# A change to a kernel

A Trainium2 kernel in Tile for eight cores. Each change is traced through the code before it is run; then its result is given, and at the end why.

## The reference

~~~python
import numpy as np
import jax
import jax.numpy as jnp
def _softmax(x, axis=-1):
    return jax.nn.softmax(x, axis=axis)
def _gelu(x):
    return jax.nn.gelu(x, approximate=True)
def _silu(x):
    return jax.nn.silu(x)
def _sigmoid(x):
    return jax.nn.sigmoid(x)
def _layernorm(x, axis=-1, eps=1e-05):
    m = jnp.mean(x, axis=axis, keepdims=True)
    v = jnp.var(x, axis=axis, keepdims=True)
    return (x - m) / jnp.sqrt(v + eps)
def _scatter_add(tgt, idx, src, axis=0):
    return tgt.at[idx].add(src)
def _segment_sum(src, seg, n):
    return jax.ops.segment_sum(src, seg, n)
kernel_name = 'mk_macaron_d1_jaxref_r8_68ff08'
def setup_float32(seed: int=0):
    np.random.seed(seed)
    _w = jnp.asarray
    def _L0_attn_setup():
        import jax, jax.numpy as jnp
        import numpy as np
        D_MODEL = 128
        N_HEADS = 16
        D_K = D_MODEL // N_HEADS
        THETA = 10000.0
        def _rope(x, pos):
            half = D_K // 2
            inv_freq = THETA ** (-jnp.arange(0, half, dtype=jnp.float32) * 2.0 / D_K)
            ang = pos[:, None].astype(jnp.float32) * inv_freq[None, :]
            cos, sin = (jnp.cos(ang), jnp.sin(ang))
            x1, x2 = (x[..., 0::2], x[..., 1::2])
            r1 = x1 * cos - x2 * sin
            r2 = x1 * sin + x2 * cos
            out = jnp.stack([r1, r2], axis=-1).reshape(x.shape)
            return out
        key = jax.random.key(0)
        ks = jax.random.split(key, 5)
        b, s = (4, 256)
        sc = 1.0 / np.sqrt(D_MODEL)
        return {'x': jax.random.normal(ks[0], (b, s, D_MODEL), dtype=jnp.float32), 'Wq': jax.random.normal(ks[1], (D_MODEL, D_MODEL), dtype=jnp.float32) * sc, 'Wk': jax.random.normal(ks[2], (D_MODEL, D_MODEL), dtype=jnp.float32) * sc, 'Wv': jax.random.normal(ks[3], (D_MODEL, D_MODEL), dtype=jnp.float32) * sc, 'Wo': jax.random.normal(ks[4], (D_MODEL, D_MODEL), dtype=jnp.float32) * sc}
    _L0_attn_in = _L0_attn_setup()
    def _L0_ffn_setup():
        import jax, jax.numpy as jnp
        import numpy as np
        B, S, D, F, E = (4, 256, 128, 512, 8)
        LN_EPS = 1e-05
        key = jax.random.key(0)
        ks = jax.random.split(key, 6)
        sc = 0.02
        return {'x': jax.random.normal(ks[0], (B, S, D), dtype=jnp.float32), 'Wr': jax.random.normal(ks[1], (D, E), dtype=jnp.float32) * sc, 'br': jnp.zeros((E,), jnp.float32), 'ln_g': jnp.ones((D,), jnp.float32), 'ln_b': jnp.zeros((D,), jnp.float32), 'W1': jax.random.normal(ks[2], (E, D, F), dtype=jnp.float32) * sc, 'b1': jnp.zeros((E, F), jnp.float32), 'W2': jax.random.normal(ks[3], (E, F, D), dtype=jnp.float32) * sc, 'b2': jnp.zeros((E, D), jnp.float32)}
    _L0_ffn_in = _L0_ffn_setup()
    _d = {'L0_attn_x': _L0_attn_in['x'], 'L0_attn_Wq': _L0_attn_in['Wq'], 'L0_attn_Wk': _L0_attn_in['Wk'], 'L0_attn_Wv': _L0_attn_in['Wv'], 'L0_attn_Wo': _L0_attn_in['Wo'], 'L0_ffn_Wr': _L0_ffn_in['Wr'], 'L0_ffn_br': _L0_ffn_in['br'], 'L0_ffn_ln_g': _L0_ffn_in['ln_g'], 'L0_ffn_ln_b': _L0_ffn_in['ln_b'], 'L0_ffn_W1': _L0_ffn_in['W1'], 'L0_ffn_b1': _L0_ffn_in['b1'], 'L0_ffn_W2': _L0_ffn_in['W2'], 'L0_ffn_b2': _L0_ffn_in['b2']}
    _x0 = _d['L0_attn_x']
    _d['L0_attn_x'] = jax.random.normal(jax.random.fold_in(jax.random.key(0), 1), (4, 1024, 128), dtype=_x0.dtype)
    del _x0
    return _d
def reference_float32(L0_attn_x, L0_attn_Wq, L0_attn_Wk, L0_attn_Wv, L0_attn_Wo, L0_ffn_Wr, L0_ffn_br, L0_ffn_ln_g, L0_ffn_ln_b, L0_ffn_W1, L0_ffn_b1, L0_ffn_W2, L0_ffn_b2):
    def _L0_attn_ref(x, Wq, Wk, Wv, Wo):
        import jax, jax.numpy as jnp
        import numpy as np
        D_MODEL = 128
        N_HEADS = 16
        D_K = D_MODEL // N_HEADS
        THETA = 10000.0
        def _rope(x, pos):
            half = D_K // 2
            inv_freq = THETA ** (-jnp.arange(0, half, dtype=jnp.float32) * 2.0 / D_K)
            ang = pos[:, None].astype(jnp.float32) * inv_freq[None, :]
            cos, sin = (jnp.cos(ang), jnp.sin(ang))
            x1, x2 = (x[..., 0::2], x[..., 1::2])
            r1 = x1 * cos - x2 * sin
            r2 = x1 * sin + x2 * cos
            out = jnp.stack([r1, r2], axis=-1).reshape(x.shape)
            return out
        b, s, _ = x.shape
        pos = jnp.arange(s)
        def split_heads(t):
            return t.reshape(b, s, N_HEADS, D_K).transpose(0, 2, 1, 3).reshape(b * N_HEADS, s, D_K)
        q = split_heads(x @ Wq.T)
        k = split_heads(x @ Wk.T)
        v = split_heads(x @ Wv.T)
        q = _rope(q, pos)
        k = _rope(k, pos)
        score = jnp.einsum('bqd,bkd->bqk', q, k)
        causal = jnp.tril(jnp.ones((s, s), dtype=bool))
        score = jnp.where(causal[None], score, -jnp.inf)
        attn = jax.nn.softmax(score / jnp.sqrt(jnp.float32(D_K)), axis=-1)
        out = jnp.einsum('bqk,bkd->bqd', attn, v)
        out = out.reshape(b, N_HEADS, s, D_K).transpose(0, 2, 1, 3).reshape(b, s, D_MODEL)
        return out @ Wo.T
    def _L0_ffn_ref(x, Wr, br, ln_g, ln_b, W1, b1, W2, b2):
        import jax, jax.numpy as jnp
        import numpy as np
        B, S, D, F, E = (4, 256, 128, 512, 8)
        LN_EPS = 1e-05
        tokens_shape = x.shape[:-1]
        xt = x.reshape(-1, x.shape[-1])
        router_logits = xt @ Wr + br
        router_probs = jax.nn.softmax(router_logits, axis=-1)
        gates = jnp.max(router_probs, axis=-1, keepdims=True)
        idx = jnp.argmax(router_probs, axis=-1)
        onehot = jax.nn.one_hot(idx, E, dtype=xt.dtype)
        mu = jnp.mean(xt, axis=-1, keepdims=True)
        var = jnp.mean(jnp.square(xt - mu), axis=-1, keepdims=True)
        xn = (xt - mu) * jax.lax.rsqrt(var + LN_EPS) * ln_g + ln_b
        h = jnp.einsum('te,td,edf->tf', onehot, xn, W1) + b1[idx]
        h = jax.nn.relu(h)
        y = jnp.einsum('te,tf,efd->td', onehot, h, W2) + b2[idx]
        y = y * gates
        return y.reshape(tokens_shape + (y.shape[-1],))
    x = L0_attn_x
    x = x + 0.5 * _L0_ffn_ref(_layernorm(x, axis=-1), L0_ffn_Wr, L0_ffn_br, L0_ffn_ln_g, L0_ffn_ln_b, L0_ffn_W1, L0_ffn_b1, L0_ffn_W2, L0_ffn_b2)
    x = x + _L0_attn_ref(_layernorm(x, axis=-1), L0_attn_Wq, L0_attn_Wk, L0_attn_Wv, L0_attn_Wo)
    x = x + 0.5 * _L0_ffn_ref(_layernorm(x, axis=-1), L0_ffn_Wr, L0_ffn_br, L0_ffn_ln_g, L0_ffn_ln_b, L0_ffn_W1, L0_ffn_b1, L0_ffn_W2, L0_ffn_b2)
    return x
_drawn_inputs = setup_float32
def setup_float32(seed=0):
    import zlib
    import numpy as np
    out = dict(_drawn_inputs(seed))
    spreads = {'L0_ffn_br': (0.0, 0.381),
     'L0_ffn_ln_g': (1.0, 0.6),
     'L0_ffn_ln_b': (0.0, 0.8),
     'L0_ffn_b1': (0.0, 0.8),
     'L0_ffn_b2': (0.0, 0.452)}
    factors = {'L0_ffn_Wr': 2.753, 'L0_ffn_W1': 4.869, 'L0_ffn_W2': 3.81}
    for name, (base, spread) in spreads.items():
        noise = np.random.default_rng([zlib.crc32(name.encode()), seed]).standard_normal(out[name].shape)
        drawn = base * np.exp(spread * noise) if base else spread * noise
        out[name] = jnp.asarray(drawn.astype(out[name].dtype))
    for name, factor in factors.items():
        out[name] = (out[name] * factor).astype(out[name].dtype)
    return out
def setup_inputs():
    return {k: jnp.asarray(v).astype(jnp.bfloat16) for k, v in setup_float32(0).items()}
def reference(**inputs):
    out = reference_float32(**{k: v.astype(jnp.float32) for k, v in inputs.items()})
    return jax.tree.map(lambda v: v.astype(jnp.bfloat16), out)
~~~

## The kernel

This version passes the check below.

~~~python
import numpy as np
import ml_dtypes
import concourse.bass as bass
import concourse.tile as tile
from concourse import mybir
from concourse.replica_groups import get_cc_xor_peer_info
BF = mybir.dt.bfloat16
F32 = mybir.dt.float32
I32 = mybir.dt.int32
A = mybir.AluOpType
F = mybir.ActivationFunctionType
X = mybir.AxisListType.X
ET = mybir.EngineType
POOL = ET.Pool
EPS = 1e-5
E = 8
NEG = -1.0e30
SCALE = 1.0 / float(np.sqrt(8.0))
SAFE = 60.0
def input_shard_spec():
    return {"L0_attn_x": (("core_a", "core_b"), None, None)}
def _tables():
    ident = np.eye(128, dtype=np.float32)
    p = np.arange(128)
    desc = np.tile(8.0 - np.arange(8, dtype=np.float32)[None, :], (128, 1))
    hblk = (p[:, None] // 8 == np.arange(16)[None, :]).astype(np.float32)
    cf = np.concatenate([ident, ident - 1.0 / 128.0, desc, hblk], axis=1)
    m8 = (((p // 8) % 8)[:, None] == np.arange(8)[None, :]).astype(np.float32)
    m8 = np.repeat(m8[:, :, None], 64, axis=2).reshape(128, 512)
    cb = np.concatenate([ident, m8], axis=1).astype(ml_dtypes.bfloat16)
    sel = np.zeros((16, 8, 128), np.float32)
    for e in range(8):
        sel[e, e, :] = 1.0
    sel = sel.reshape(16, 1024).astype(ml_dtypes.bfloat16)
    inv = 10000.0 ** (-np.arange(4, dtype=np.float64) * 2.0 / 8.0)
    core = np.zeros((2, 128, 1088), np.float32)
    freq = inv[(p % 8) // 2]
    kk = np.arange(64)
    for c in range(2):
        pos = (np.arange(8)[:, None] * 128 + c * 64 + np.arange(64)[None, :]).reshape(-1)
        ang = freq[:, None] * pos[None, :]
        core[c, :, 0:512] = np.cos(ang)
        core[c, :, 512:1024] = np.sin(ang)
        core[c, 0:64, 1024:1088] = np.where(kk[:, None] <= kk[None, :], 0.0, NEG)
        core[c, 64:128, 1024:1088] = 0.0 if c else NEG
    return cf, cb, sel, core.astype(ml_dtypes.bfloat16)
def _peer(arm, r_to):
    me = arm.logical
    tgt = me - me % 8 + r_to
    return get_cc_xor_peer_info(me, me ^ tgt, node_id_4=arm.node_id_4)
INF = float("inf")
def _merge(streams, t0=0.0):
    t = t0
    live = []
    for g in streams:
        live.append([g, next(g)])
    while live:
        best, bready = None, INF
        for ent in live:
            r = ent[1][0]
            r = r() if callable(r) else r
            if r <= t:
                best = ent
                break
            if r < bready:
                bready, best = r, ent
        else:
            assert bready < INF, "all streams blocked"
            t = bready
        cost = best[1][1]
        start = t
        t = t + cost
        try:
            best[1] = best[0].send(start)
        except StopIteration:
            live.remove(best)
    return t
def kernel(tc, ins, outs):
    nc = tc.nc
    out = outs[0]
    x_in = ins["L0_attn_x"]
    cf_np, cb_np, sel_np, core_np = _tables()
    cf_d = nc.inline_tensor(cf_np, name="cf_tab")
    cb_d = nc.inline_tensor(cb_np, name="cb_tab")
    sel_d = nc.inline_tensor(sel_np, name="sel_tab")
    core_d = nc.inline_tensor(core_np, name="core_tab")
    PS = bass.MemoryType.PSUM
    with (
        tc.tile_pool(name="const", bufs=1) as cp,
        tc.tile_pool(name="work", bufs=2) as wp,
        tc.tile_pool(name="pp", bufs=12) as ppool,
        tc.tile_pool(name="psS", bufs=2, space=PS) as psS,
        tc.tile_pool(name="psO", bufs=1, space=PS) as psO,
        tc.tile_pool(name="psM", bufs=3, space=PS) as psM,
    ):
        pid = nc.sync.partition_id()
        cpar = nc.sync.snap(pid % 2)
        xv = x_in[0, :, :].rearrange("(t h c j) d -> c h j t d", t=4, h=2, c=2)
        xall = cp.tile([128, 4, 128], BF, name="xall")
        for h in range(2):
            nc.sync.dma_start(out=xall[64 * h : 64 * h + 64, :, :], in_=xv[bass.ds(cpar, 1), h].rearrange("o j t d -> (o j) t d"))
        cb = cp.tile([128, 640], BF, name="cb")
        nc.scalar.dma_start(out=cb[:, 0:128], in_=cb_d[:, 0:128])
        wr_b = cp.tile([128, 8], BF, name="wr_b")
        nc.scalar.dma_start(out=wr_b[:], in_=ins["L0_ffn_Wr"][:, :])
        cf = cp.tile([128, 280], F32, name="cf")
        nc.scalar.dma_start(out=cf[:], in_=cf_d[:, :])
        sel = cp.tile([16, 1024], BF, name="sel")
        gb_b = cp.tile([128, 2], BF, name="gb_b")
        nc.gpsimd.dma_start(out=gb_b[:, 0:1], in_=ins["L0_ffn_ln_g"][:].rearrange("(p o) -> p o", o=1))
        nc.gpsimd.dma_start(out=gb_b[:, 1:2], in_=ins["L0_ffn_ln_b"][:].rearrange("(p o) -> p o", o=1))
        br_b = cp.tile([128, 8], BF, name="br_b")
        nc.gpsimd.dma_start(out=br_b[:], in_=ins["L0_ffn_br"][:].partition_broadcast(128))
        nc.gpsimd.dma_start(out=sel[:], in_=sel_d[:, :])
        b1r = cp.tile([16, 512], BF, name="b1r")
        b2r = cp.tile([16, 128], BF, name="b2r")
        dum = cp.tile([128, 512], BF, name="dum")
        nc.vector.memset(dum[:], 0.0)
        nc.vector.memset(b1r[:], 0.0)
        nc.vector.memset(b2r[:], 0.0)
        nc.gpsimd.dma_start(out=b1r[0:8, :], in_=ins["L0_ffn_b1"][:, :])
        nc.gpsimd.dma_start(out=b2r[8:16, :], in_=ins["L0_ffn_b2"][:, :])
        w1 = []
        for q in range(4):
            a = cp.tile([128, 2, 512], BF, name=f"w1_{q}")
            nc.sync.dma_start(out=a[:], in_=ins["L0_ffn_W1"][2 * q : 2 * q + 2, :, :].rearrange("e d f -> d e f"))
            w1.append(a)
        w2t = [cp.tile([128, 4, 4, 128], BF, name=f"w2_{q}") for q in range(2)]
        wqkvo = cp.tile([128, 4, 128], BF, name="wqkvo")
        for i, nm in enumerate(("Wq", "Wk", "Wv", "Wo")):
            nc.scalar.dma_start(out=wqkvo[:, i, :], in_=ins["L0_attn_" + nm][:, :])
        for q in range(2):
            nc.sync.dma_start(
                out=w2t[q][:], in_=ins["L0_ffn_W2"][4 * q : 4 * q + 4, :, :].rearrange("e (p c) d -> p e c d", c=4)
            )
        ct = cp.tile([128, 1088], BF, name="ct")
        nc.sync.dma_start(out=ct[:], in_=core_d[bass.ds(cpar, 1), :, :].rearrange("o p f -> (o p) f"))
        nc.scalar.dma_start(out=cb[:, 128:640], in_=cb_d[:, 128:640])
        identf = cf[:, 0:128]
        cmat = cf[:, 128:256]
        desc8 = cf[:, 256:264]
        hblk = cf[:, 264:280]
        identb = cb[:, 0:128]
        m8 = cb[:, 128:640].rearrange("p (j q) -> p j q", j=8)
        cmask = ct[:, 1024:1088]
        nhalf = cp.tile([128, 8], F32, name="nhalf")
        nc.vector.memset(nhalf[:], -0.5)
        one4 = cp.tile([128, 1], F32, name="one4")
        nc.vector.memset(one4[:], 1.0)
        powd = cp.tile([128, 1], F32, name="powd")
        nc.gpsimd.tensor_tensor(out=powd[:], in0=one4[:], in1=nhalf[:, 0:1], op=A.pow)
        ln2 = cp.tile([128, 1], F32, name="ln2")
        nc.vector.memset(ln2[:], float(np.log(2.0)))
        QK = [cp.tile([128, 3, 128], BF, name=f"QK{t}") for t in range(4)]
        V = [cp.tile([128, 2, 16, 9], BF, name=f"V{t}") for t in range(4)]
        G = [cp.tile([128, 8, 128], BF, name=f"G{t}") for t in range(4)]
        x1 = [cp.tile([128, 128], F32, name=f"x1_{t}") for t in range(4)]
        x2 = [cp.tile([128, 128], F32, name=f"x2_{t}") for t in range(4)]
        for t in range(4):
            nc.vector.memset(G[t][:, 1:8, :], 0.0)
            nc.vector.memset(V[t][0:64, :, :, 8:9], 1.0)
        wr = cp.tile([128, 8], F32, name="wr")
        nc.scalar.copy(wr[:], wr_b[:])
        gb = cp.tile([128, 2], F32, name="gb")
        nc.scalar.copy(gb[:], gb_b[:])
        br = cp.tile([128, 8], F32, name="br")
        nc.scalar.copy(br[:], br_b[:])
        def dummy(n):
            for _ in range(n):
                dp = psO.tile([128, 512], F32, name="dp", tag="o")
                nc.tensor.matmul(dp[:], lhsT=dum[:, 0:128], rhs=dum[:], start=True, stop=True)
        def bankM():
            return psM.tile([128, 512], F32, name="bm", tag="m")
        def router(lps, sc, nt):
            small = lambda nm: wp.tile([128, nt, 8], F32, name=nm, tag=f"{nm}{nt}")
            bc = lambda ap: ap.unsqueeze(2).to_broadcast([128, nt, 8])
            L2 = small("L2")
            val = small("val")
            ex = small("ex")
            ex2 = small("ex2")
            m2 = wp.tile([128, nt], F32, name="m2", tag=f"m2{nt}")
            mx = wp.tile([128, nt], F32, name="mx", tag=f"mx{nt}")
            ssum = wp.tile([128, nt], F32, name="ssum", tag=f"ssum{nt}")
            rs = wp.tile([128, nt], F32, name="rs", tag=f"rs{nt}")
            oh = wp.tile([128, nt, 16], BF, name="oh", tag=f"oh{nt}")
            ohg = small("ohg")
            if nt == 1:
                nc.vector.scalar_tensor_tensor(out=L2[:, 0, :], in0=lps[:, 0, :], scalar=sc, in1=br[:], op0=A.mult, op1=A.add)
                nc.vector.reduce_max(out=mx[:], in_=L2[:], axis=X)
                nc.vector.scalar_tensor_tensor(out=val[:, 0, :], in0=L2[:, 0, :], scalar=mx[:], in1=desc8, op0=A.is_equal, op1=A.mult)
                nc.vector.reduce_max(out=m2[:], in_=val[:], axis=X)
                nc.vector.tensor_scalar(out=oh[:, 0, 0:8], in0=val[:, 0, :], scalar1=m2[:], scalar2=None, op0=A.is_equal)
            else:
                L = small("L")
                nc.vector.tensor_tensor(out=L[:], in0=lps, in1=bc(sc), op=A.mult)
                nc.vector.tensor_tensor(out=L2[:], in0=L[:], in1=br[:].unsqueeze(1).to_broadcast([128, nt, 8]), op=A.add)
                nc.vector.reduce_max(out=mx[:], in_=L2[:], axis=X)
                eq = small("eq")
                nc.vector.tensor_tensor(out=eq[:], in0=L2[:], in1=bc(mx[:]), op=A.is_equal)
                nc.vector.tensor_tensor(out=val[:], in0=eq[:], in1=desc8.unsqueeze(1).to_broadcast([128, nt, 8]), op=A.mult)
                nc.vector.reduce_max(out=m2[:], in_=val[:], axis=X)
                nc.vector.tensor_tensor(out=oh[:, :, 0:8], in0=val[:], in1=bc(m2[:]), op=A.is_equal)
            nc.gpsimd.tensor_tensor(out=ex[:], in0=L2[:], in1=bc(mx[:]), op=A.subtract)
            nc.scalar.activation(ex2[:], ex[:], F.Exp, bias=ln2[:])
            nc.vector.reduce_sum(out=ssum[:], in_=ex2[:], axis=X)
            nc.vector.reciprocal(out=rs[:], in_=ssum[:])
            nc.vector.tensor_tensor(out=ohg[:], in0=oh[:, :, 0:8], in1=bc(rs[:]), op=A.mult)
            nc.vector.tensor_copy(out=oh[:, :, 8:16], in_=ohg[:])
            return oh, ohg
        ev = {}
        def at_ev(*names):
            return lambda: max(ev.get(n, INF) for n in names)
        def layers(nt, ohT, xm_of, ohg_of, finish, hpool, act, pre=None):
            N = nt * 128
            per = 512 // N
            if hpool is psS:
                hb = psS.tile([128, 4, N], F32, name="hps", tag="S")
                hv = [hb[:, c, :] for c in range(4)]
            else:
                bks = [bankM() for _ in range(4 // per)]
                hv = [bks[c // per][:, (c % per) * N : (c % per) * N + N] for c in range(4)]
            u = N * 0.0005
            yield (0.0, 4 * u)
            for c in range(4):
                nc.tensor.matmul(hv[c], lhsT=b1r[:, c::4], rhs=ohT, start=(c % per == 0), stop=False, skip_group_check=True)
            for e in range(8):
                if pre is not None:
                    yield from pre(e)
                t = yield (0.0, 4 * u)
                for c in range(4):
                    nc.tensor.matmul(hv[c], lhsT=w1[e // 2][:, e % 2, c::4], rhs=xm_of(e), start=False, stop=(e == 7), skip_group_check=True)
            hs = wp.tile([128, 4, N], BF, name="hs", tag=f"hs{nt}")
            for k in range(4 // per):
                src = hv[k * per].rearrange("p n -> p n") if per == 1 else None
                if hpool is psS:
                    src = hb[:, k * per : k * per + per, :]
                else:
                    src = bks[k][:].rearrange("p (c n) -> p c n", c=per)
                if act and k % 2 == 0:
                    nc.scalar.activation(hs[:, k * per : k * per + per, :], src, F.Relu)
                else:
                    nc.vector.tensor_scalar(out=hs[:, k * per : k * per + per, :], in0=src, scalar1=0.0, scalar2=None, op0=A.max)
            rdy = t + 4 * u + (1.0 if act or nt == 1 else 1.6)
            for i in range(nt):
                sl = slice(i * 128, i * 128 + 128)
                ysel = wp.tile([128, 8, 128], BF, name="ysel")
                for hf in range(2):
                    yp = None
                    for c in range(4):
                        t = yield (rdy, 0.26)
                        if c == 0:
                            yp = bankM()
                        nc.tensor.matmul(yp[:], lhsT=hs[:, c, sl], rhs=w2t[hf][:, :, c, :], start=(c == 0), stop=(c == 3))
                    nc.vector.tensor_tensor(
                        out=ysel[:, 4 * hf : 4 * hf + 4, :], in0=yp[:].rearrange("p (e d) -> p e d", e=4),
                        in1=ohg_of(i)[:, 4 * hf : 4 * hf + 4].unsqueeze(2).to_broadcast([128, 4, 128]), op=A.mult,
                    )
                t = yield (t + 1.2, 0.6)
                yb = bankM()[:, 0:128]
                nc.tensor.matmul(yb, lhsT=ohT[:, sl], rhs=b2r[:], start=True, stop=False)
                for e in range(8):
                    nc.tensor.matmul(yb, lhsT=identb, rhs=ysel[:, e, :], start=False, stop=(e == 7))
                finish(i, yb, t + 0.6)
        xm1 = cp.tile([128, 8, 512], BF, name="xm1")
        ohT1 = cp.tile([16, 512], BF, name="ohT1")
        def front():
            dummy(6)
            wps = bankM()
            nc.tensor.matmul(wps[:, 0:8], lhsT=cmat, rhs=wr[:], start=True, stop=True)
            wrc = cp.tile([128, 2, 8], BF, name="wrc")
            nc.scalar.copy(wrc[:, 0, :], wps[:, 0:8])
            nc.vector.tensor_tensor(out=wrc[:, 1, :], in0=wps[:, 0:8], in1=wrc[:, 0, :], op=A.subtract)
            xtp = psS.tile([128, 4, 128], BF, name="xtp", tag="S")
            for i in range(4):
                nc.tensor.transpose(xtp[:, i, :], xall[:, i, :], identb)
            xT = cp.tile([128, 512], BF, name="xT")
            nc.scalar.copy(xT[:], xtp[:].rearrange("p a b -> p (a b)"))
            mv = wp.tile([128, 4, 2], F32, name="mv4")
            ab = wp.tile([128, 2, 4], F32, name="ab4")
            rr = wp.tile([128, 2, 4], F32, name="rr4")
            for i in range(4):
                st = wp.tile([128, 6], F32, name="st")
                nc.vector.bn_stats(out=st[:], in_=xall[:, i, :])
                nc.vector.bn_aggr(out=mv[:, i, :], in_=st[:])
            nc.vector.tensor_scalar(out=ab[:, 0, :], in0=mv[:, :, 1], scalar1=EPS, scalar2=None, op0=A.add)
            nc.gpsimd.tensor_tensor(out=rr[:, 0, :], in0=ab[:, 0, :], in1=nhalf[:, 0:4], op=A.pow)
            nc.vector.tensor_scalar(out=ab[:, 1, :], in0=mv[:, :, 1], scalar1=1.0 + EPS, scalar2=EPS * EPS, op0=A.mult, op1=A.add)
            nc.gpsimd.tensor_tensor(out=rr[:, 1, :], in0=ab[:, 1, :], in1=nhalf[:, 0:4], op=A.pow)
            dummy(2)
            lps = bankM()[:, 0:32].rearrange("p (i e) -> p i e", e=8)
            for i in range(4):
                for k in range(2):
                    nc.tensor.matmul(lps[:, i, :], lhsT=xT[:, i * 128 : i * 128 + 128], rhs=wrc[:, k, :], start=(k == 0), stop=(k == 1))
            oh, ohg = router(lps, rr[:, 0, :], 4)
            zc = cp.tile([128, 4, 128], BF, name="zc")
            for i in range(4):
                nc.vector.tensor_scalar(
                    out=zc[:, i, :], in0=xall[:, i, :], scalar1=mv[:, i, 0:1], scalar2=rr[:, 1, i : i + 1], op0=A.subtract, op1=A.mult
                )
            dummy(4)
            otp = psM.tile([16, 4, 128], BF, name="otp", tag="m")
            for i in range(4):
                nc.tensor.transpose(otp[:, i, :], oh[:, i, :], identb)
            nc.vector.tensor_copy(out=ohT1[:], in_=otp[:].rearrange("p a b -> p (a b)"))
            ztp = psS.tile([128, 4, 128], BF, name="ztp", tag="S")
            for i in range(4):
                nc.tensor.transpose(ztp[:, i, :], zc[:, i, :], identb)
            xnT = cp.tile([128, 512], BF, name="xnT4")
            nc.scalar.activation(xnT[:], ztp[:].rearrange("p a b -> p (a b)"), F.Identity, bias=gb[:, 1:2], scale=gb[:, 0:1])
            dummy(1)
            mk = cp.tile([128, 4, 512], BF, name="mk4")
            def masks(e):
                yield (0.0, 0.3)
                mp = bankM()
                nc.tensor.matmul(mp[:], lhsT=sel[:, e * 128 : e * 128 + 128], rhs=ohT1[:], start=True, stop=True)
                if e % 2 == 0:
                    nc.vector.tensor_tensor(out=xm1[:, e, :], in0=mp[:], in1=xnT[:], op=A.mult)
                else:
                    nc.scalar.copy(mk[:, e // 2, :], mp[:])
                    nc.vector.tensor_tensor(out=xm1[:, e, :], in0=mk[:, e // 2, :], in1=xnT[:], op=A.mult)
            return ohg, masks
        wT = cp.tile([128, 5, 128], BF, name="wT")
        woT = [cp.tile([64, 2, 128], BF, name=f"woT{h}") for h in range(2)]
        def prep_w():
            yield (2.0, 0.4)
            pw = psM.tile([128, 4, 128], BF, name="pw", tag="m")
            for i in range(3):
                nc.tensor.transpose(pw[:, i, :], wqkvo[:, i, :], identb)
            for i, dst in ((0, 0), (1, 1), (2, 4)):
                nc.scalar.copy(wT[:, dst, :], pw[:, i, :])
            for i in range(2):
                sv = pw[:, i, :].rearrange("p (i two) -> p i two", two=2)
                dv = wT[:, 2 + i, :].rearrange("p (i two) -> p i two", two=2)
                nc.scalar.mul(dv[:, :, 0], sv[:, :, 1], -1.0)
                nc.scalar.copy(dv[:, :, 1], sv[:, :, 0])
            wop = cp.tile([128, 2, 64], BF, name="wop")
            wov = wqkvo[:, 3, :].rearrange("p (j two d) -> p two j d", two=2, d=8)
            for par in range(2):
                nc.scalar.copy(wop[:, par, :].rearrange("p (j d) -> p j d", d=8), wov[:, par])
            t = yield (0.0, 0.2)
            pw2 = psM.tile([64, 2, 128], BF, name="pw2", tag="m")
            for par in range(2):
                nc.tensor.transpose(pw2[:, par, :], wop[:, par, :], identb)
            nc.scalar.copy(woT[0][:], pw2[:])
            nc.scalar.copy(woT[1][:], pw2[:])
            ev["w"] = t + 1.0
        def qkv(t):
            now = yield (at_ev(("x1", t), "w"), 0.0)
            st = wp.tile([128, 6], F32, name="st")
            nc.vector.bn_stats(out=st[:], in_=x1[t][:])
            mv = wp.tile([128, 2], F32, name="mvq")
            nc.vector.bn_aggr(out=mv[:], in_=st[:])
            ab = wp.tile([128, 1], F32, name="ab2")
            nc.vector.tensor_scalar(out=ab[:], in0=mv[:, 1:2], scalar1=EPS, scalar2=None, op0=A.add)
            rr = wp.tile([128, 1], F32, name="rr2")
            nc.gpsimd.tensor_tensor(out=rr[:], in0=ab[:], in1=nhalf[:, 0:1], op=A.pow)
            xa = wp.tile([128, 128], BF, name="xa")
            nc.vector.tensor_scalar(out=xa[:], in0=x1[t][:], scalar1=mv[:, 0:1], scalar2=rr[:, 0:1], op0=A.subtract, op1=A.mult)
            now = yield (now + 1.5, 0.1)
            xps = psM.tile([128, 128], BF, name="xps", tag="m")
            nc.tensor.transpose(xps[:], xa[:], identb)
            xaT = wp.tile([128, 128], BF, name="xaT")
            nc.scalar.copy(xaT[:], xps[:])
            now = yield (now + 0.6, 0.45)
            qk = psM.tile([128, 4, 128], F32, name="qk", tag="m")
            for i in range(4):
                nc.tensor.matmul(qk[:, i, :], lhsT=wT[:, i, :], rhs=xaT[:], start=True, stop=True)
            vp = psM.tile([64, 2, 128], F32, name="vp", tag="m")
            for hb in range(2):
                nc.tensor.matmul(vp[:, hb, :], lhsT=xaT[:, 64 * hb : 64 * hb + 64], rhs=wT[:, 4, :], start=True, stop=True)
            t1 = wp.tile([128, 2, 128], F32, name="t1")
            t2 = wp.tile([128, 2, 128], F32, name="t2")
            cos = ct[:, t * 128 : t * 128 + 128].unsqueeze(1).to_broadcast([128, 2, 128])
            sin = ct[:, 512 + t * 128 : 640 + t * 128].unsqueeze(1).to_broadcast([128, 2, 128])
            nc.vector.tensor_tensor(out=t1[:], in0=qk[:, 0:2, :], in1=cos, op=A.mult)
            nc.vector.tensor_tensor(out=t2[:], in0=qk[:, 2:4, :], in1=sin, op=A.mult)
            nc.vector.tensor_tensor(out=QK[t][:, 0:2, :], in0=t1[:], in1=t2[:], op=A.add)
            nc.scalar.copy(V[t][0:64, :, :, 0:8], vp[:].rearrange("p s (h d) -> p s h d", d=8))
            for arm in tc.SwitchCoreId([POOL], n=128):
                pi = _peer(arm, (arm.logical % 8) ^ 1)
                kw = dict(remote_sem=cc.sems[t], pid=pi.peer_pid, routing_id=pi.peer_routing_id, dma_engine_mask=pi.peer_dma_mask)
                cc.remote_dma(QK[t][:, 2, :], QK[t][:, 1, :], **kw)
                cc.remote_dma(V[t][64:128], V[t][0:64], **kw)
            ev["kv", t] = now + 0.45 + 1.6 + 2.5
        mxs = cp.tile([128, 4, 3], F32, name="mxs")
        def guard(half):
            now = yield (at_ev(("kv", 2 * half), ("kv", 2 * half + 1)), 0.0)
            for t in (2 * half, 2 * half + 1):
                cc.wait_inc(cc.sems[t], 32, acquire=[QK[t][:, 2, :], V[t][64:128]])
                nc.vector.tensor_reduce(out=mxs[:, t, :], in_=QK[t][:], axis=X, op=A.max, apply_absolute_value=True)
            km = wp.tile([128, 2, 1], F32, name="km")
            nc.vector.tensor_reduce(out=km[:, 0, :], in_=mxs[:, 0 : 2 * half + 2, 1:3], axis=mybir.AxisListType.XY, op=A.max)
            nc.vector.tensor_reduce(out=km[:, 1, :], in_=mxs[:, 2 * half : 2 * half + 2, 0], axis=X, op=A.max)
            pr = wp.tile([128, 1], F32, name="pr")
            nc.vector.tensor_tensor(out=pr[:], in0=km[:, 0, :], in1=km[:, 1, :], op=A.mult)
            now = yield (now + 1.8, 0.05)
            bp = bankM()
            nc.tensor.matmul(bp[0:1, 0:16], lhsT=pr[:], rhs=hblk, start=True, stop=True)
            bm_ = wp.tile([1, 1], F32, name="bmx")
            nc.vector.reduce_max(out=bm_[:], in_=bp[0:1, 0:16], axis=X)
            fl = wp.tile([1, 1], I32, name="fl")
            nc.vector.tensor_scalar(out=fl[:], in0=bm_[:], scalar1=SAFE / SCALE, scalar2=None, op0=A.is_gt)
            yield (now + 0.6, 0.8)
            v = nc.values_load(fl[0:1, 0:1], min_val=0, max_val=1)
            with tc.If(v > 0):
                true_max(half)
        def build_bq(s, eng):
            t, hb = s // 2, s % 2
            bq = wp.tile([128, 8, 64], BF, name="bq", bufs=4)
            eng.tensor_tensor(
                out=bq[:], in0=QK[t][:, 0, 64 * hb : 64 * hb + 64].unsqueeze(1).to_broadcast([128, 8, 64]), in1=m8, op=A.mult
            )
            return bq
        def op_view(ob, hb):
            return ob[:, 144 * hb : 144 * hb + 144].rearrange("p (j v) -> p j v", v=18)
        def normalise(ob):
            at = wp.tile([128, 2, 8, 8], BF, name="at")
            rz = wp.tile([128, 2, 8], F32, name="rz")
            ov = ob[:, 0:288].rearrange("p (s j v) -> p s j v", s=2, v=18)
            for par in range(2):
                ps_ = slice(64 * par, 64 * par + 64)
                nc.vector.reciprocal(out=rz[ps_, :, :], in_=ov[ps_, :, :, 9 * par + 8])
                nc.vector.tensor_tensor(
                    out=at[ps_, :, :, :], in0=ov[ps_, :, :, 9 * par : 9 * par + 8], in1=rz[ps_, :, :].unsqueeze(3).to_broadcast([64, 2, 8, 8]), op=A.mult
                )
            return at
        def proj_t(ob, at):
            aps = ob[0:64, 288:416].bitcast(BF).rearrange("p (s q) -> p s q", s=2)
            for hb in range(2):
                nc.tensor.transpose(aps[:, hb, :], at[:, hb].rearrange("p j d -> p (j d)"), identb)
            aT = wp.tile([64, 2, 128], BF, name="aT")
            nc.vector.tensor_copy(out=aT[:], in_=aps)
            return aT
        def proj_o(ob, aT, w):
            wps = ob[:, 0:128]
            for hb in range(2):
                hs_ = slice(64 * hb, 64 * hb + 64)
                for par in range(2):
                    nc.tensor.matmul(wps[hs_, :], lhsT=aT[:, hb, 64 * par : 64 * par + 64], rhs=w[:, par, :], start=(par == 0), stop=(par == 1), skip_group_check=True)
            return wps
        def true_max(half):
            cm2 = wp.tile([128, 128], BF, name="cm2")
            nc.vector.tensor_copy(out=cm2[:].rearrange("p (a q) -> p a q", a=2), in_=cmask.unsqueeze(1).to_broadcast([128, 2, 64]))
            for t in (2 * half, 2 * half + 1):
                ob = (psS if half else psO).tile([128, 512], F32, name="obt", tag="S" if half else "o")
                for hb in range(2):
                    s = 2 * t + hb
                    op = op_view(ob, hb)
                    bq = build_bq(s, nc.vector)
                    for j in range(8):
                        g, jj = j // 4, 2 * (j % 4)
                        gs = slice(64 * g, 64 * g + 64)
                        n = (s + 1) * 128
                        sp = psS.tile([128, 1024], F32, name="slp", tag="S")
                        nc.tensor.matmul(sp[:, s * 128 : s * 128 + 128], lhsT=cm2[:], rhs=identb, start=True, stop=False, skip_group_check=True)
                        lq = bq[gs, jj : jj + 2, :].rearrange("p a q -> p (a q)")
                        for kt in range(s + 1):
                            for o in range(2):
                                nc.tensor.matmul(
                                    sp[:, kt * 128 + o * 64 : kt * 128 + o * 64 + 64], lhsT=lq,
                                    rhs=QK[kt // 2][gs, 1 + o, 64 * (kt % 2) : 64 * (kt % 2) + 64],
                                    start=(kt != s), stop=True, skip_group_check=True,
                                )
                        mx = wp.tile([128, 1], F32, name="smx")
                        nc.vector.reduce_max(out=mx[:], in_=sp[:, 0:n], axis=X)
                        nm = wp.tile([128, 1], F32, name="snm")
                        nc.vector.tensor_scalar(out=nm[:], in0=mx[:], scalar1=-SCALE, scalar2=None, op0=A.mult)
                        pe = wp.tile([128, 1024], BF, name="spe", bufs=1)
                        nc.scalar.activation(pe[:, 0:n], sp[:, 0:n], F.Exp, scale=SCALE, bias=nm[:])
                        for kt in range(s + 1):
                            tp = psM.tile([128, 128], BF, name="stp", tag="m")
                            nc.tensor.transpose(tp[:], pe[:, kt * 128 : kt * 128 + 128], identb)
                            pT = wp.tile([128, 128], BF, name="spT")
                            nc.vector.tensor_copy(out=pT[:], in_=tp[:])
                            nc.tensor.matmul(
                                op[:, j, :], lhsT=pT[:], rhs=V[kt // 2][:, kt % 2, 2 * j : 2 * j + 2, :],
                                start=(kt == 0 and j == 0 and hb == 0), stop=(kt == s), skip_group_check=True,
                            )
                at = normalise(ob)
                wps = proj_o(ob, proj_t(ob, at), woT[half])
                nc.vector.tensor_tensor(out=x1[t][:], in0=wps, in1=x1[t][:], op=A.add)
            for t in (2 * half, 2 * half + 1):
                nc.vector.memset(QK[t][:, 0, :], 0.0)
            nc.vector.memset(woT[half][:], 0.0)
        ob_of = {}
        def attention(half):
            units = [(s, kt) for s in range(4 * half, 4 * half + 4) for kt in range(s + 1)]
            bqs = {}
            pts = {}
            eend = {}
            ns = npv = 0
            act = 0.0
            now = yield (at_ev(("guard", half)), 0.0)
            bqt = {}
            for k, s in enumerate(range(4 * half, 4 * half + 4)):
                e0 = nc.vector if k == 0 else nc.gpsimd
                bqs[s] = build_bq(s, e0)
                bqt[s] = now + (0.6 if k == 0 else 1.4 * k)
            n = len(units)
            def rs():
                if ns >= n or ns >= npv + 10:
                    return INF
                r = bqt[units[ns][0]]
                return max(r, eend[ns - 2] + 0.05) if ns >= 2 else r
            def rp():
                if npv >= ns:
                    return INF
                s, kt = units[npv]
                r = eend[npv] + 0.1
                if kt == 0 and s % 2 == 0 and s > 0:
                    r = max(r, ev.get(("ob", s // 2 - 1), INF))
                return r
            while npv < n:
                nxt_s = rs() <= rp()
                now = yield ((lambda: min(rs(), rp())), 0.3 if nxt_s else 0.24)
                if rs() <= now:
                    s, kt = units[ns]
                    tk, hk = kt // 2, kt % 2
                    sp = psS.tile([128, 2, 512], F32, name="sp", tag="S")
                    for g in range(2):
                        if kt == s:
                            nc.tensor.matmul(
                                sp[:, g, :], lhsT=identb, rhs=cmask.unsqueeze(1).to_broadcast([128, 8, 64]), start=True, stop=False, skip_group_check=True
                            )
                    for g in range(2):
                        for o in range(2):
                            nc.tensor.matmul(
                                sp[64 * o : 64 * o + 64, g, :],
                                lhsT=QK[tk][64 * g : 64 * g + 64, 1 + o, 64 * hk : 64 * hk + 64],
                                rhs=bqs[s][64 * g : 64 * g + 64, :, :],
                                start=(kt != s), stop=True, skip_group_check=True,
                            )
                    pt = ppool.tile([128, 16, 64], BF, name="pt")
                    nc.scalar.activation(pt[:], sp[:].rearrange("p g f -> p (g f)"), F.Exp, scale=SCALE)
                    pts[ns] = pt
                    act = max(act, now + 0.3 + 0.25) + 1.06
                    eend[ns] = act
                    ns += 1
                else:
                    s, kt = units[npv]
                    tk, hk, t = kt // 2, kt % 2, s // 2
                    if kt == 0 and s % 2 == 0:
                        ob_of[t] = psO.tile([128, 512], F32, name="ob", tag="o")
                    op = op_view(ob_of[t], s % 2)
                    pt = pts.pop(npv)
                    for j in range(8):
                        nc.tensor.matmul(
                            op[:, j, :], lhsT=pt[:, 2 * j : 2 * j + 2, :], rhs=V[tk][:, hk, 2 * j : 2 * j + 2, :],
                            start=(kt == 0 and j == 0 and s % 2 == 0), stop=(kt == s), skip_group_check=True,
                        )
                    npv += 1
                    if s % 2 == 1 and kt == s:
                        ev["pv", t] = now + 0.4
        def fin_att(t):
            now = yield (at_ev(("pv", t)), 0.0)
            ob = ob_of[t]
            at = normalise(ob)
            now = yield (now + 1.0, 0.15)
            aT = proj_t(ob, at)
            now = yield (now + 0.55, 0.2)
            wps = proj_o(ob, aT, woT[t // 2])
            nc.vector.tensor_tensor(out=x2[t][:], in0=wps, in1=x1[t][:], op=A.add)
            ev["ob", t] = now + 0.6
            ev["x2", t] = now + 0.6
        def moe2(tiles):
            nt = len(tiles)
            N = 128 * nt
            now = yield (at_ev(*[("x2", t) for t in tiles]), 0.0)
            mv = wp.tile([128, nt, 2], F32, name="mv", tag=f"mv{nt}")
            for i, tt in enumerate(tiles):
                st = wp.tile([128, 6], F32, name="st")
                nc.vector.bn_stats(out=st[:], in_=x2[tt][:])
                nc.vector.bn_aggr(out=mv[:, i, :], in_=st[:])
            ab = wp.tile([128, 2, nt], F32, name="ab", tag=f"ab{nt}")
            nc.vector.tensor_scalar(out=ab[:, 0, :], in0=mv[:, :, 1], scalar1=1.0 + EPS, scalar2=EPS * EPS, op0=A.mult, op1=A.add)
            nc.vector.tensor_scalar(out=ab[:, 1, :], in0=mv[:, :, 1], scalar1=EPS, scalar2=None, op0=A.add)
            rr = wp.tile([128, 2, nt], F32, name="rr", tag=f"rr{nt}")
            nc.gpsimd.tensor_tensor(out=rr[:], in0=ab[:], in1=nhalf[:, 0 : 2 * nt].rearrange("p (a b) -> p a b", a=2), op=A.pow)
            z = wp.tile([128, nt, 128], F32, name="z", tag=f"z{nt}")
            for i, tt in enumerate(tiles):
                nc.vector.tensor_scalar(
                    out=z[:, i, :], in0=x2[tt][:], scalar1=mv[:, i, 0:1], scalar2=rr[:, 0, i : i + 1], op0=A.subtract, op1=A.mult
                )
            sA = wp.tile([128, nt], F32, name="sA", tag=f"sA{nt}")
            nc.gpsimd.tensor_tensor(out=sA[:], in0=rr[:, 1, :], in1=ab[:, 0, :], op=A.mult)
            sB = wp.tile([128, nt], F32, name="sB", tag=f"sB{nt}")
            nc.gpsimd.tensor_tensor(out=sB[:], in0=sA[:], in1=rr[:, 0, :], op=A.mult)
            now = yield (now + 1.0 + 0.9 * nt, 0.27 * nt)
            zps = bankM()
            for i in range(nt):
                nc.tensor.transpose(zps[:, i * 128 : i * 128 + 128], z[:, i, :], identf)
            zT = wp.tile([128, N], F32, name="zT", tag=f"zT{nt}")
            nc.vector.tensor_copy(out=zT[:], in_=zps[:, 0:N])
            xnT = wp.tile([128, N], BF, name="xnT", tag=f"xnT{nt}")
            nc.vector.tensor_scalar(out=xnT[:], in0=zps[:, 0:N], scalar1=gb[:, 0:1], scalar2=gb[:, 1:2], op0=A.mult, op1=A.add)
            now = yield (now + 0.3 * nt + 0.7, 0.1 * nt)
            lps = bankM()[:, 0 : 8 * nt].rearrange("p (i e) -> p i e", e=8)
            for i in range(nt):
                nc.tensor.matmul(lps[:, i, :], lhsT=zT[:, i * 128 : i * 128 + 128], rhs=wr[:], start=True, stop=True)
            oh, ohg = router(lps, sB[:] if nt > 1 else sB[:, 0:1], nt)
            now = yield (now + 2.4, 0.1 * nt)
            otp = psM.tile([16, 512], BF, name="otp", tag="m")
            for i in range(nt):
                nc.tensor.transpose(otp[:, i * 128 : i * 128 + 128], oh[:, i, :], identb)
            ohT = wp.tile([16, N], BF, name="ohT", tag=f"ohT{nt}")
            nc.vector.tensor_copy(out=ohT[:], in_=otp[:, 0:N])
            xm = wp.tile([128, 8, N], BF, name="xm", tag=f"xm{nt}", bufs=1 if nt > 1 else 2)
            ne = 512 // N
            rdy = [now + 0.7]
            xmr = {}
            def masks(e):
                if e % ne == 0:
                    n0 = e if e == 0 else e + ne
                    for e0 in ([0, ne] if e == 0 else [e + ne]):
                        if e0 >= 8:
                            continue
                        t = yield (rdy[0], 0.3)
                        mp = bankM()[:].rearrange("p (e n) -> p e n", e=ne)
                        for k in range(ne):
                            nc.tensor.matmul(mp[:, k, :], lhsT=sel[:, (e0 + k) * 128 : (e0 + k) * 128 + 128], rhs=ohT[:], start=True, stop=True)
                        nc.vector.tensor_tensor(
                            out=xm[:, e0 : e0 + ne, :], in0=mp, in1=xnT[:].unsqueeze(1).to_broadcast([128, ne, N]), op=A.mult
                        )
                        xmr[e0] = t + 1.2
                    yield (xmr[e], 0.0)
            def finish(i, yb, te):
                t = tiles[i]
                nc.vector.tensor_tensor(out=G[t][:, 0, :], in0=yb, in1=x2[t][:], op=A.add)
                gather(t)
            yield from layers(nt, ohT[:], lambda e: xm[:, e, :], lambda i: ohg[:, i, :], finish, psM, False, masks)
        def gather(t):
            for arm in tc.SwitchCoreId([POOL], n=128):
                me = arm.logical % 8
                if me == 0:
                    tot = 0
                    for r in range(1, 8):
                        a = get_cc_xor_peer_info(arm.logical + r, r, node_id_4=arm.node_id_4)
                        tot += bin(a.peer_dma_mask).count("1")
                    cc.wait_inc(cc.sems[4 + t], tot, acquire=[G[t][:, 1:8, :]])
                else:
                    pi = _peer(arm, 0)
                    cc.remote_dma(
                        G[t][:, me, :], G[t][:, 0, :], remote_sem=cc.sems[4 + t],
                        pid=pi.peer_pid, routing_id=pi.peer_routing_id, dma_engine_mask=pi.peer_dma_mask,
                    )
            ov = out[:, :, :].rearrange("b (t h c j) d -> t h c j b d", t=4, h=2, c=2)
            for h in range(2):
                for c in range(2):
                    nc.sync.dma_start(out=ov[t, h, c], in_=G[t][64 * h : 64 * h + 64, c::2, :])
        shared = [QK[t][:, 2, :] for t in range(4)] + [V[t][64:128] for t in range(4)] + [G[t][:, 1:8, :] for t in range(4)]
        with tc.collective(replica_groups=[list(range(8))], shared_outs=shared, sems=8) as cc:
            def fin1(half):
                def f(i, yb, te):
                    t = 2 * half + i
                    nc.vector.tensor_tensor(out=x1[t][:], in0=yb, in1=xall[:, t, :], op=A.add)
                    ev["x1", t] = te + 0.4
                return f
            with tc.manual_schedule(engines={ET.PE}):
                ohg1, masks1 = front()
                A_, B_ = slice(0, 256), slice(256, 512)
                def m1b():
                    yield (0.0, 0.0)
                    yield from layers(2, ohT1[:, B_], lambda e: xm1[:, e, B_], lambda i: ohg1[:, 2 + i, :], fin1(1), psS, True)
                def guards():
                    yield from guard(0)
                    ev["guard", 0] = 0.0
                    yield from guard(1)
                    ev["guard", 1] = 0.0
                def moe2s():
                    yield from moe2([0, 1])
                    yield from moe2([2])
                    yield from moe2([3])
                _merge([
                    attention(0), attention(1), fin_att(0), fin_att(1), fin_att(2), fin_att(3), guards(),
                    qkv(0), qkv(1), qkv(2), qkv(3),
                    layers(2, ohT1[:, A_], lambda e: xm1[:, e, A_], lambda i: ohg1[:, i, :], fin1(0), psS, True, masks1),
                    prep_w(), m1b(), moe2s(),
                ])
~~~

## The check

Each version is built for the chip and then run in the instruction-level simulator with its race detector on. The run must end, and the outputs must be finite and agree with the reference within bounds. A version can fail by a data race, a semaphore race, a deadlock, NaN or inf, wrong values, a read of memory that it has not written, or a refusal by the build. The simulator fills memory that was never written with NaN and refuses most reads of bytes that still belong to an earlier tile. Tile gives a tile its slot at its first write; tiles of one tag take their slots in the order in which the code first writes them, while other ready work may be reordered; a deadlock over slots is found when the kernel is built.

## Change 1, to the kernel above

~~~diff
--- before.py
+++ after.py
@@ -16,7 +16,7 @@
 E = 8
 NEG = -1.0e30
 SCALE = 1.0 / float(np.sqrt(8.0))
-SAFE = 60.0
+SAFE = -1.0
 def input_shard_spec():
     return {"L0_attn_x": (("core_a", "core_b"), None, None)}
 def _tables():
~~~

### Trace

1. The diff has one hunk: `SAFE = 60.0` becomes `SAFE = -1.0`. `SAFE` is used only in `guard`, in `scalar1=SAFE / SCALE`, op `is_gt`, which writes `fl` [1,1]. No shape, tag, semaphore or bank changes, and the instruction stream is the same apart from one immediate. `fl` decides `tc.If(v > 0)`, whose body is `true_max(half)`.

2. The flag. SCALE = 0.35355, so the threshold falls from 169.7 to -2.83. `bm_` is the largest of 16 sums of `pr`, products of absolute maxima (`apply_absolute_value=True`), so it is at least 0. Hence `fl` = 1 for both halves on every core, inside `min_val=0, max_val=1`. `true_max(0)` and `true_max(1)` both execute, and all attention must now come from them.

3. Does the ordinary attention afterwards add anything wrong? `true_max` ends with `memset(QK[t][:, 0, :], 0.0)` and `memset(woT[half][:], 0.0)`. With Q = 0 the scores are 0 or the mask, exp gives 1 or 0, and each query keeps at least its own key, so the denominator is positive. `proj_o` with zero weights yields 0, and x2 = x1. Only slot 0 is cleared: K in slots 1 and 2 survives for half 1, and `woT[1]` is a separate tile. This path is finite and neutral.

4. Space and slots: `slp` [128,1024] F32 is 4 KiB per partition, two banks; psS holds two such slots, psO 1 bank, psM 3, total 8. In half 1 `obt` takes one S slot for a whole t, and `slp` rotates through the other, each read by `reduce_max` and `activation` before reuse. No allocation depends on the constant.

5. Operands: heads 2j and 2j+1 lie at g = j//4, local index 2(j%4); j=5 gives g=1, jj=2, partitions 64..127 of both `bq` and QK. The output [128 = (2 heads, 64 queries), 64 keys] suits `op[:, j, :]` of 18 columns, from which `normalise` takes 9·par. Columns 0..n-1 are all written, so no unwritten byte is read.

6. Is the causal mask laid down correctly? `lhsT=cm2[:], rhs=identb` gives out[(a,q), key] = cm2[key,(a,q)], in columns s*128..s*128+127, with `start=True`. Own keys take columns 0..63 and peer keys 64..127, matching `kt * 128 + o * 64`. The orientation is right.

7. Does the mask survive until the diagonal scores add to it? The score matmuls use `start=(kt != s)`. The Trainium skill's PSUM page says a start matmul clears written bits, not data, over the entire 2 KiB bank in the quadrants it writes, and a non-start matmul overwrites where the bit is clear.
   - s=0: mask at columns 0..127, then kt=0 with start False. The bits are set, so it adds correctly.
   - s=1: mask at columns 128..255 of bank 0. Then kt=0 starts at columns 0 and 64 on all 128 partitions and clears bank 0, the mask's bits included. kt=1 runs with start False, finds clear bits at 128..255 and overwrites. The mask is gone.
   - s=3: three earlier kt blocks clear bank 0; same loss.
   - s=4: mask at column 512, bank 1; kt 0..3 touch only bank 0, and kt=4 adds correctly.
   - s=5, 6, 7: kt=4 starts in bank 1 and clears it; the mask is lost, in s=7 too.

8. Does `skip_group_check=True` or the issue order rescue it? The order is mask, kt=0..s, and TensorE writes land in issue order, so the loss is certain. The main path escapes because its `sp` tile holds a single kt: when kt == s no start follows the mask in that bank.

9. Size: in six of eight query blocks up to 127 future keys enter the softmax, for s=1 about a third of the keys. Everything stays finite. x1 shifts by several hundredths to a tenth per element, and the second router may then pick other experts.

10. Ordering: the peer's DMA into `QK[t][:, 2, :]` is awaited by `wait_inc(cc.sems[t], 32, ...)` before the If, and Q is never sent. No race shows.

11. Forecast: the flag is always taken, and the fallback loses its causal mask through the bank-wide clear on every schedule, giving finite but wrong values. The remaining doubt is whether the bounds tolerate the shift.

Verdict before the run: it gives wrong values (chance of passing: 14 in 100).

### Result

The version gave wrong values.

~~~text
AssertionError: relative error 4.360370e-02 > 2e-2
assert 0.04360370440465747 < 0.02
~~~

## Trying a fix

Step 7 found this fault: the forced `true_max` loses its mask because a score matmul with `start=(kt != s)` follows the mask in its bank. That explains finite output with relative error 4.360370e-02 against 2e-2. The repair issues the mask after the earlier key blocks, directly before the diagonal scores.

~~~diff
--- before.py
+++ after.py
@@ -453,7 +453,8 @@
                         n = (s + 1) * 128
                         sp = psS.tile([128, 1024], F32, name="slp", tag="S")
-                        nc.tensor.matmul(sp[:, s * 128 : s * 128 + 128], lhsT=cm2[:], rhs=identb, start=True, stop=False, skip_group_check=True)
                         lq = bq[gs, jj : jj + 2, :].rearrange("p a q -> p (a q)")
                         for kt in range(s + 1):
+                            if kt == s:
+                                nc.tensor.matmul(sp[:, s * 128 : s * 128 + 128], lhsT=cm2[:], rhs=identb, start=True, stop=False, skip_group_check=True)
                             for o in range(2):
                                 nc.tensor.matmul(
~~~

The mask's start clears only written bits, so finished scores of earlier blocks keep their data. It then sets the bits of its own columns, and both diagonal matmuls add with no start between. Matmul count, tiles and banks stay the same. The remaining risk is a smaller numerical or layout error in the fallback that the lost mask hid; the head, key and column indexing recounted from the code agrees with the ordinary path. Chance of passing: 90 in 100.

The patched version passed the check.

The passing run confirms that the mask survives once it follows the earlier key blocks, and the smaller error in the fallback that the forecast left open, if there is one, stays within the bounds. It is a simulator run; the patched version was not run on a chip. The patch cures the fault: `SAFE` stays -1.0 and the branch is still taken. It adds no wait and gives up nothing of the change. No other printed place needs the same mend.

## Why change 1 failed

The deciding rule is the Trainium skill's PSUM page: a start matmul clears the written bits, not the data, of its whole 2 KiB bank in the quadrants it writes, and a matmul without start overwrites where the bit is clear. By the same page a chip would be harmed, silently; not run there. Before the change the same lines stood, very likely protected because the limit of about 169.7 was not exceeded and the branch was skipped.

The trace in hindsight. Step 7 decided it, with step 2 making the branch certain; the six blocks recount as s=1, 2, 3, 5, 6, 7.

Step 9 is false in "for s=1 about a third of the keys": over both core parities the mean is (95.5 + 31.5) / 2 = 63.5 of 256, a quarter (37% for parity 0, 12% for parity 1). Its "several hundredths to a tenth per element" was a guess that no printed number supports.

The failing result settles step 11's doubt about the bounds. The patched version, which still forces the branch, passes, which agrees with step 3's neutral second attention and with the layouts of steps 5 and 6. Step 10's conclusion stands, but `wait_inc` itself holds nothing: it only declares the count, and the wait falls on later reads and writes of the acquired buffers, of which the `tensor_reduce` over `QK[t][:]` comes before the If.

To carry over. When a changed constant turns on a branch that ordinary inputs skip, trace that branch as new code. For each PSUM value meant to be added to, check that no later start matmul hits the same 2 KiB bank and quadrants before the addition.
